# A change to a kernel

A Trainium2 kernel in raw Bass. Each change is traced through the code before it is run; then its result is given, and at the end why.

## The kernel

This version passes the check below. Parts that the changes do not touch are left out, as marked.

~~~python
from contextlib import ExitStack
import concourse.bass as bass
from concourse import mybir
P = 128
ALU = mybir.AluOpType
ACT = mybir.ActivationFunctionType
F32 = mybir.dt.float32
F32R = mybir.dt.float32r
BF16 = mybir.dt.bfloat16
# ... lines 10 to 19 stand in the diff
def sweep(eng, count, ring, low, high, body):
    first, end = 1 - low // ring, (count - high) // ring
    def written_out(i):
        body(i // ring, i % ring, lambda d: 0 <= i + d < count)
    for i in range(-high, first * ring):
        written_out(i)
    with eng.Fori(first, end) as j:
        for s in range(ring):
            body(j, s, lambda d: True)
    for i in range(end * ring, count - low):
        written_out(i)
def sage_kernel(nc, x_in, src_in, dst_in, weights, out):
    N, D = x_in.shape
    E = src_in.shape[0]
    K = D // P
    NODE_TILES = -(-N // P)
    LAST_ROWS = N - (NODE_TILES - 1) * P
    EDGE_TILES = -(-E // P)
    EDGES = EDGE_TILES * P
    EDGE_ROWS = E // EDGE_TILES
# ... lines 40 to 45 stand in the diff
            return ctx.enter_context(nc.sbuf_tensor(name, shape, dt))
        def sem(name):
            return ctx.enter_context(nc.semaphore(name))
        def sems(name, n):
            return [sem(f"{name}{i}") for i in range(n)]
        node_x = nc.dram_tensor("node_x", [NODE_TILES * P, D], F32).ap()
        edge_table = nc.dram_tensor("edge_table", [EDGES + 1, D], F32).ap()
        bank = [ctx.enter_context(nc.psum_tensor(f"bank{i}", [P, 512], F32)) for i in range(8)]
        stage = {m: sb(f"stage_{m}", [P, K, D], F32) for m in "plr"}
        w_high = {m: sb(f"w_high_{m}", [P, K, D], F32R) for m in "plr"}
        w_low = {m: sb(f"w_low_{m}", [P, K, D], F32R) for m in "plr"}
        bias_stage = {m: sb(f"bias_stage_{m}", [P, D], F32) for m in "pl"}
        bias = {m: sb(f"bias_{m}", [P, D], F32) for m in "pl"}
# ... lines 59 to 63 left out
        below = sb("below", [P, P], F32)
# ... lines 65 to 71 stand in the diff
        digit_b = sb("digit_b", [P, P], BF16)
        ident_b = sb("ident_b", [P, P], BF16)
        dst_i = sb("dst_i", [P, EDGE_TILES], I32)
        src_i = sb("src_i", [P, EDGE_TILES], I32)
        hi_i = sb("hi_i", [P, EDGE_TILES], I32)
        lo_i = sb("lo_i", [P, EDGE_TILES], I32)
# ... lines 78 to 84 stand in the diff
        start = sb("start", [P, P], F32)
# ... lines 86 to 89 left out
        rank_in_tile = sb("rank_in_tile", [P, EDGE_TILES], F32)
        rank_i = sb("rank_i", [P, EDGE_TILES], I32)
        rank_hi = sb("rank_hi", [P, EDGE_TILES], F32)
        rank_lo = sb("rank_lo", [P, EDGE_TILES], F32)
        edge_count = sb("edge_count", [P, EDGE_TILES], F32)
        sorted_dst_i = sb("sorted_dst_i", [P, EDGE_TILES], I32)
        sorted_dst = sb("sorted_dst", [P, EDGE_TILES], F32)
        sorted_hi = sb("sorted_hi", [P, EDGE_TILES], F32)
        sorted_lo = sb("sorted_lo", [P, EDGE_TILES], F32)
        sorted_src = sb("sorted_src", [P, EDGE_TILES], I32)
        sorted_share = sb("sorted_share", [P, EDGE_TILES], F32)
        dst_row = sb("dst_row", [P, 1 + EDGES], F32)
        hot = dst_row[:, 1:1 + EDGES].bitcast(BF16).rearrange("p (a t c) -> p a t c", a=2, c=P)
# ... lines 103 to 108 left out
        same = sb("same", [P, EDGE_RING, P], F32R)
        carries = sb("carries", [P, EDGE_RING, P], F32)
        h_pre = sb("h_pre", [P, D], F32)
        h_high = sb("h_high", [P, D], F32R)
        h_low = sb("h_low", [P, D], F32R)
        agg = sb("agg", [P, EDGE_RING, K, P], F32)
        agg_high = sb("agg_high", [P, K, P], F32R)
        agg_low = sb("agg_low", [P, K, P], F32R)
# ... lines 117 to 122 stand in the diff
                words = ring * width // (2 if dt == BF16 else 1)
                view = flat[:, at:at + words].bitcast(dt)
                views.append(view.rearrange("p (s c) -> p s c", s=ring))
                at += words
# ... lines 127 to 148 stand in the diff
        in_rstd = sb("in_rstd", [P, NODE_RING], F32)
# ... lines 150 to 155 left out
        w_loaded = {m: sem(f"w_loaded_{m}") for m in "plr"}
        bias_loaded = {m: sem(f"bias_loaded_{m}") for m in "pl"}
        affine_loaded = sem("affine_loaded")
        w_high_done = {m: sem(f"w_high_done_{m}") for m in "plr"}
        w_low_done = {m: sem(f"w_low_done_{m}") for m in "plr"}
        shift_done = sem("shift_done")
        bias_product = {m: sem(f"bias_product_{m}") for m in "pl"}
        bias_done = {m: sem(f"bias_done_{m}") for m in "pl"}
# ... lines 164 to 169 stand in the diff
        hot_done = sem("hot_done")
        counted = sem("counted")
        prep = sem("prep")
        prep_pe = sem("prep_pe")
        lookup_counts = sem("lookup_counts")
        diag_done = sem("diag_done")
        row_done = sem("row_done")
        hot_t_done = sem("hot_t_done")
        in_tile_done = sem("in_tile_done")
        table_copied = sem("table_copied")
        table_added = sem("table_added")
# ... lines 181 to 189 stand in the diff
        srow_done = sem("srow_done")
        srow_copied = sem("srow_copied")
        owner_ready = sem("owner_ready")
        e_idx = sem("e_idx")
        e_gathered = sems("e_gathered", EDGE_RING)
# ... lines 195 to 203 left out
        e_agg = sem("e_agg")
# ... lines 205 to 233 left out
        def reach(eng, s, value):
            if not isinstance(value, int) or value > 0:
                eng.wait_ge(s, value)
        class Phase:
            def __init__(self, l, count, ring):
                self.l, self.count, self.ring = l, count, ring
            def at(self, j, s, d):
                return j * self.ring + (s + d), (s + d) % self.ring, j + (s + d) // self.ring
            def tiles(self, t):
                return t + (self.l * self.count + 1)
# ... lines 244 to 249 stand in the diff
            return Phase(l, NODE_TILES, NODE_RING)
        def all_edge_rows_stored(eng, l):
            for s in range(EDGE_RING):
                eng.wait_ge(e_stored[s], DMA * (l + 1) * (-(-(EDGE_TILES - s) // EDGE_RING)))
# ... lines 254 to 258 left out
        def _(sp):
# ... lines 260 to 291 left out
            for l in range(LAYERS):
# ... lines 293 to 311 left out
                def move_nodes(j, s, alive):
# ... lines 313 to 318 left out
                    if alive(-2):
                        t, slot, turn = ph.at(j, s, -2)
                        last = isinstance(t, int) and t == NODE_TILES - 1 and l == LAYERS - 1
# ... lines 322 to 325 left out
                    if l == LAYERS - 1 and alive(3):
                        t, slot, turn = ph.at(j, s, 3)
                        rows = P if not isinstance(t, int) or t < NODE_TILES - 1 else LAST_ROWS
                        if not isinstance(t, int) or t >= NODE_RING:
                            sp.wait_ge(n_out, ph.tiles(t - NODE_RING))
                        sp.dma_start(residual[0:rows, slot, :], x_in[bass.ds(t * P, rows), :]
# ... lines 332 to 337 stand in the diff
        def _(pool):
            def triangle(buf, compare, sign=1):
                nc.gpsimd.affine_select(out=buf[:], in_=ones[:], compare_op=compare, fill=0.0, base=0,
                                        pattern=[[sign, P]], channel_multiplier=-sign).then_inc(consts, 1)
            nc.gpsimd.memset(dst_i[:], PAD_NODE).then_inc(pads_done, 1)
            nc.gpsimd.memset(src_i[:], 0).then_inc(pads_done, 1)
            nc.gpsimd.memset(ones[:], 1.0).then_inc(memset_done, 1)
            pool.wait_ge(memset_done, 1)
            triangle(ident, ALU.is_equal)
            triangle(below, ALU.is_gt, -1)
            triangle(above, ALU.is_gt)
            triangle(upto, ALU.is_ge)
            nc.gpsimd.iota(column_no[:], pattern=[[1, P]], base=0, channel_multiplier=0,
# ... lines 351 to 373 stand in the diff
                        return j + (s + d) // ring, (s + d) % ring, j * ring + (s + d)
# ... lines 375 to 424 left out
        def _(pe):
            def split_product(psum, a_high, a_low, m):
                for k in range(K):
                    nc.tensor.matmul(psum, a_low[:, k, :], w_high[m][:, k, :], start=(k == 0), stop=False)
                    nc.tensor.matmul(psum, a_high[:, k, :], w_low[m][:, k, :], start=False, stop=False)
                    last = nc.tensor.matmul(psum, a_high[:, k, :], w_high[m][:, k, :],
                                            start=False, stop=(k == K - 1))
                return last
            def shift_product(m, of, l):
# ... lines 434 to 437 left out
                for k in range(K):
                    last = nc.tensor.matmul(bank[6 if m == "p" else 7][:], shift_cols[:, k, :],
# ... lines 440 to 459 stand in the diff
            nc.tensor.matmul(bank[3][:, 0:P], count_lh[:], above[:], start=True, stop=True
                             ).then_inc(prep_pe, 1)
            pe.wait_ge(prep, 6)
# ... lines 463 to 465 left out
            nc.tensor.matmul(bank[5][:, 0:P], ident[:], start[:], start=True, stop=False,
# ... lines 467 to 519 stand in the diff
                    pe.wait_ge(n_summed, NODE_TILES * l)
                    shift_product("p", "p", l)
# ... lines 522 to 528 stand in the diff
                            pe.wait_ge(in_s_done, t + 1)
                        else:
                            pe.wait_ge(e_gathered[slot], ph.slot(slot, turn))
                        reach(pe, e_xt_low, ph.tiles(t - EDGE_BANKS))
                        for k in range(K):
                            last = nc.tensor.transpose(bank[slot % EDGE_BANKS][:, k * P:(k + 1) * P],
                                                       gathered[:, slot, k * P:(k + 1) * P], ident[:])
                        last.then_inc(e_turned, 1)
                    if alive(-2):
                        t, slot, turn = ph.at(j, s, -2)
                        pe.wait_ge(e_agg_low, ph.tiles(t))
                        reach(pe, e_scaled, ph.tiles(t - EDGE_BANKS))
                        split_product(bank[6 + slot % EDGE_BANKS][:], agg_high, agg_low, "l").then_inc(e_product, 1)
                    if alive(-1):
# ... lines 543 to 554 stand in the diff
                        t, slot, turn = ph.at(j, s, 0)
                        pe.wait_ge(e_xt_low, ph.tiles(t))
# ... lines 557 to 563 stand in the diff
                    if alive(2):
# ... lines 565 to 569 left out
                        reach(pe, n_xt_low, ph.tiles(t - NODE_RING))
                        for k in range(K):
                            last = nc.tensor.transpose(bank[slot][:, k * P:(k + 1) * P],
# ... lines 573 to 582 left out
        def _(act):
            act.wait_ge(consts, CONSTS)
            def high_of(m, l, k):
                act.wait_ge(w_loaded[m], DMA * (l + 1))
                if l and m != "l":
                    act.wait_ge(affine_loaded, 2 * DMA * l)
                    scale = gain[:, k:k + 1]
                else:
                    scale = 1.0
                nc.scalar.activation(w_high[m][:, k, :], stage[m][:, k, :], ACT.Identity, scale=scale
                                     ).then_inc(w_high_done[m], 1)
            for m in "plr":
                for k in range(K):
                    high_of(m, 0, k)
            for m in "pl":
                act.wait_ge(bias_loaded[m], DMA)
                nc.scalar.activation(bias[m][:], bias_stage[m][:], ACT.Identity).then_inc(bias_done[m], 1)
# ... lines 600 to 639 stand in the diff
                                     bias=eps[:]).then_inc(in_s_std, 1)
            def in_centre(t, base, slot, buf):
                act.wait_ge(in_s_off, t + (base + 1))
                nc.scalar.activation(buf[:, slot, :], buf[:, slot, :], ACT.Identity,
                                     bias=in_off[:, slot:slot + 1]).then_inc(in_s_done, 1)
            for l in range(LAYERS):
# ... lines 646 to 649 left out
                def edge_step(j, s, alive):
# ... lines 651 to 662 left out
                    if alive(-2):
# ... lines 664 to 666 left out
                        nc.scalar.activation(edge_out[:, slot, :], bank[6 + slot % EDGE_BANKS][:], ACT.Identity,
                                             scale=sorted_share[:, bass.ds(t, 1)]).then_inc(e_scaled, 1)
                    if alive(-1):
                        t, slot, turn = ph.at(j, s, -1)
                        act.wait_ge(e_agg, ph.tiles(t))
                        reach(act, e_product, ph.tiles(t - 1))
                        nc.scalar.activation(agg_high[:], agg[:, slot], ACT.Identity).then_inc(e_agg_high, 1)
                    if alive(0):
                        t, slot, turn = ph.at(j, s, 0)
# ... lines 676 to 684 stand in the diff
                def node_step(j, s, alive):
                    if alive(2):
                        t, slot, turn = ph.at(j, s, 2)
                        act.wait_ge(n_turned, ph.tiles(t))
                        reach(act, n_product, ph.tiles(t - NODE_RING))
# ... lines 690 to 717 left out
        def _(dve):
# ... lines 719 to 728 left out
            def shifted_bias(m, l):
                dve.wait_ge(bias_loaded[m], DMA * (l + 1))
                dve.wait_ge(bias_product[m], l)
                V.tensor_tensor(bias[m][:], bank[6 if m == "p" else 7][:], bias_stage[m][:], ALU.add
                                ).then_inc(bias_done[m], 1)
            dve.wait_ge(graph_loaded, 2 * DMA)
            V.tensor_scalar(hi_i[:], dst_i[:], 7, None, ALU.arith_shift_right).then_inc(digits, 1)
            V.tensor_scalar(lo_i[:], dst_i[:], 127, None, ALU.bitwise_and).then_inc(digits, 1)
            V.tensor_copy(dst_f[:], dst_i[:]).then_inc(digits, 1)
            dve.wait_ge(digits, 4)
# ... lines 739 to 752 stand in the diff
            dve.wait_ge(prep, 2)
            V.tensor_reduce(tile_start[:], bank[2][:, 0:P], mybir.AxisListType.X, ALU.add).then_inc(prep, 1)
            V.tensor_reduce(column_total[:], count_hl[:], mybir.AxisListType.X, ALU.add).then_inc(prep, 1)
            dve.wait_ge(prep, 4)
            V.tensor_scalar(start[:], bank[3][:, 0:P], tile_start[:], None, ALU.add).then_inc(prep, 1)
            V.tensor_scalar(total_cols[:], ones[:], column_total[:], None, ALU.mult).then_inc(prep, 1)
            for s in range(RANK_RING):
                V.tensor_scalar(lookup[:, s, P:2 * P], count_hl[:], -float(HALF), None, ALU.add).then_inc(lookup_counts, 1)
            dve.wait_ge(prep_pe, 3)
            V.tensor_scalar(has_edges[:], count_lh[:], 0.0, None, ALU.is_gt).then_inc(prep, 1)
            V.tensor_scalar(owner_f[:], bank[4][:, 0:P], -1.0 - BIAS_ROW, None, ALU.add).then_inc(prep, 1)
            dve.wait_ge(prep, 8)
# ... lines 765 to 798 stand in the diff
            dve.wait_ge(rank_digits, 4)
# ... lines 800 to 821 stand in the diff
            V.tensor_copy(sorted_dst[:], field[1]).then_inc(sorted_copied, 1)
            V.reciprocal(sorted_share[:], field[2]).then_inc(sorted_copied, 1)
            dve.wait_ge(sorted_copied, 3)
            V.tensor_scalar(hi_i[:], sorted_dst_i[:], 7, None, ALU.arith_shift_right).then_inc(sorted_copied, 1)
            V.tensor_scalar(lo_i[:], sorted_dst_i[:], 127, None, ALU.bitwise_and).then_inc(sorted_copied, 1)
            dve.wait_ge(sorted_copied, 5)
# ... lines 828 to 846 stand in the diff
                V.bn_aggr(out_mean[:, slot, :], in_s[:, slot, :]).then_inc(done, 1)
# ... lines 848 to 862 left out
            for l in range(LAYERS):
                if l:
# ... lines 865 to 870 stand in the diff
                        in_scale(t, 0, slot)
# ... lines 872 to 877 stand in the diff
                                        ALU.is_equal).then_inc(e_masks, 1)
# ... lines 879 to 885 left out
                    if alive(1):
# ... lines 887 to 890 left out
                        xt_low_of(l, slot, slot % EDGE_BANKS).then_inc(e_xt_low, 1)
# ... lines 892 to 896 left out
                    if alive(-1):
# ... lines 898 to 904 stand in the diff
                            dve.wait_ge(e_masks, ph.tiles(t))
                            for k in range(K):
# ... lines 907 to 913 stand in the diff
                                        ).then_inc(e_agg_low, 1)
                    if alive(0):
                        t, slot, turn = ph.at(j, s, 0)
                        dve.wait_ge(e_projected, ph.tiles(t))
                        reach(dve, e_h_low, ph.tiles(t - 1))
                        if l == 0:
                            dve.wait_ge(in_s_rstd, t + 1)
                            last = V.scalar_tensor_tensor(
                                out=h_pre[:], in0=bank[2 + slot % EDGE_BANKS][:], scalar=in_rstd[:, slot:slot + 1],
                                in1=bias["p"][:], op0=ALU.mult, op1=ALU.add)
                        else:
                            last = V.tensor_tensor(h_pre[:], bank[2 + slot % EDGE_BANKS][:], bias["p"][:], ALU.add)
# ... lines 926 to 1025 left out
        return nc.dram_tensor(name, a.shape, mybir.dt.from_np(a.dtype), kind="ExternalInput").ap()
# ... lines 1027 to 1045 left out
~~~

## The check

Each version is built for the chip and then run in the instruction-level simulator with its race detector on. The run must end, and the outputs must be finite and agree with the reference within bounds. A version can fail by a data race, a semaphore race, a deadlock, NaN or inf, wrong values, a read of memory that it has not written, or a refusal by the build. The simulator fills memory that was never written with NaN and refuses most reads of bytes that still belong to an earlier tile. The race detector takes semaphore waits and drains, with what follows from them, as order. Queue order serves between TensorE's matmuls and transposes, except in the row-tile case below; on another engine it does not order a compute instruction's write after an earlier compute instruction's read, whatever the distance. It also counts as data races, when nothing orders them, two engines on one PSUM bank and 32-partition quadrant, reads included; two matmuls from different row tiles of one tiling mode into one bank and quadrant; and two Pool instructions in which different Q7 cores both read or both write the same 16 partitions, the cores being counted from each operand's start partition. A wait on an engine's compute instruction covers its earlier compute instructions. Most reads of SBUF or PSUM bytes last written under another tensor's name are refused, padding included.

## Change 1, to the kernel above

~~~diff
--- before.py
+++ after.py
@@ -10,10 +10,12 @@
 I32 = mybir.dt.int32
 EPS = 1e-5
 LAYERS = 3
-CONSTS = 14
+CONSTS = 12
 DMA = 16
 RANK_RING = 4
 RANK_BANKS = 2
+CHUNK = 4
+CHUNKS = 2
 EDGE_RING = 4
 EDGE_BANKS = 2
 NODE_RING = 4
@@ -40,6 +42,9 @@
     PAD_NODE = NODE_TILES * P
     BIAS_ROW = EDGES
     HALF = EDGES // 2
+    STEP = CHUNK * CHUNKS
+    STEPS = EDGE_TILES // STEP
+    assert EDGE_TILES % STEP == 0
     assert D == 512 and EDGE_ROWS * EDGE_TILES == E and EDGE_ROWS <= P and NODE_TILES < P and HALF < 4096
     with ExitStack() as ctx:
         def sb(name, shape, dt):
@@ -65,7 +70,6 @@
         above = sb("above", [P, P], F32)
         upto = sb("upto", [P, P], F32)
         column_no = sb("column_no", [P, P], F32)
-        column_no_b = sb("column_no_b", [P, P], BF16)
         partition_no = sb("partition_no", [P, 1], F32)
         eps = sb("eps", [P, 1], F32)
         ones_b = sb("ones_b", [P, P], BF16)
@@ -78,7 +82,7 @@
         dst_f = sb("dst_f", [P, EDGE_TILES], F32)
         hi_f = sb("hi_f", [P, EDGE_TILES], F32)
         lo_f = sb("lo_f", [P, EDGE_TILES], F32)
-        src_f = sb("src_f", [P, EDGE_TILES], F32)
+        edge_values = sb("edge_values", [P, EDGE_TILES, 3], F32)
         count_lh = sb("count_lh", [P, P], F32)
         count_hl = sb("count_hl", [P, P], F32)
         minus_half = sb("minus_half", [P, 1], F32)
@@ -117,6 +121,11 @@
         edge_out = sb("edge_out", [P, EDGE_RING, D], F32)
         xt_high = sb("xt_high", [P, NODE_RING, K, P], F32R)
         xt_low = sb("xt_low", [P, NODE_RING, K, P], F32R)
+        x_tile = sb("x_tile", [P, NODE_RING, D], F32)
+        residual = sb("residual", [P, NODE_RING, D], F32)
+        owner_idx = sb("owner_idx", [P, NODE_RING], I32)
+        edge_row = sb("edge_row", [P, NODE_RING, D], F32)
+        y = sb("y", [P, NODE_RING, D], F32)
         def carve(buf, shapes):
             flat, at, views = buf[:].rearrange(buf_axes[len(buf[:].shape)]), 0, []
             for ring, width, dt in shapes:
@@ -127,22 +136,17 @@
             assert at <= EDGE_RING * D
             return views
         buf_axes = {3: "p a b -> p (a b)", 4: "p a b c -> p (a b c)"}
-        diag_hi, diag_lo, unused = carve(edge_out, [
-            (RANK_RING, P, BF16),
-            (RANK_RING, P, BF16),
+        diag_hi, diag_lo, unused = carve(y, [
+            (STEP, P, BF16),
+            (STEP, P, BF16),
             (3 * RANK_RING, P, BF16)])
         hot_t, lookup = carve(xt_high, [
             (RANK_RING, P, F32R),
             (RANK_RING, 2 * P, F32R)])
-        place, place_tile, placed = carve(agg, [
-            (RANK_RING, P, F32),
-            (RANK_RING, EDGE_TILES, F32),
-            (RANK_RING, 3 * EDGE_TILES, F32)])
-        x_tile = sb("x_tile", [P, NODE_RING, D], F32)
-        residual = sb("residual", [P, NODE_RING, D], F32)
-        owner_idx = sb("owner_idx", [P, NODE_RING], I32)
-        edge_row = sb("edge_row", [P, NODE_RING, D], F32)
-        y = sb("y", [P, NODE_RING, D], F32)
+        place, = carve(agg, [(STEP, P, F32)])
+        place_tile, placed = carve(edge_out, [
+            (STEP, EDGE_TILES, F32),
+            (STEP, 3 * EDGE_TILES, F32)])
         in_stats = sb("in_stats", [P, NODE_RING, 6], F32)
         in_mean = sb("in_mean", [P, NODE_RING, 2], F32)
         in_std = sb("in_std", [P, NODE_RING], F32)
@@ -164,6 +168,7 @@
         bias_stored = sem("bias_stored")
         consts = sem("consts")
         memset_done = sem("memset_done")
+        rows_cleared = sem("rows_cleared")
         pads_done = sem("pads_done")
         graph_loaded = sem("graph_loaded")
         digits = sem("digits")
@@ -181,9 +186,9 @@
         looked_up = sem("looked_up")
         rank_read = sem("rank_read")
         rank_digits = sem("rank_digits")
-        place_done = sem("place_done")
+        place_tile_done = sem("place_tile_done")
         placed_done = sem("placed_done")
-        sorted_tile = sem("sorted_tile")
+        sorted_chunk = sem("sorted_chunk")
         sorted_copied = sem("sorted_copied")
         sorted_ready = sem("sorted_ready")
         sdiag_done = sem("sdiag_done")
@@ -244,6 +249,10 @@
             def slot(self, slot, turn):
                 per_layer = -(-(self.count - slot) // self.ring)
                 return turn * DMA + (self.l * per_layer + 1) * DMA
+        def over_tiles(row, count=CHUNK):
+            return row.rearrange("p (t c) -> p t c", t=1).to_broadcast([P, count, row.shape[1]])
+        def over_columns(values, columns=P):
+            return values.rearrange("p (t c) -> p t c", c=1).to_broadcast([P, values.shape[1], columns])
         def edges(l):
             return Phase(l, EDGE_TILES, EDGE_RING)
         def nodes(l):
@@ -332,6 +341,8 @@
                                      ).then_inc(n_residual[slot], DMA)
                 if l:
                     all_nodes_stored(sp, l - 1)
+                else:
+                    sp.wait_ge(rows_cleared, 2)
                 sweep(sp, NODE_TILES, NODE_RING, -2, 5, move_nodes)
             all_nodes_stored(sp, LAYERS - 1)
         @block.gpsimd
@@ -351,23 +362,41 @@
                            allow_small_or_imprecise_dtypes=True).then_inc(consts, 1)
             nc.gpsimd.iota(partition_no[:], pattern=[[1, 1]], base=0, channel_multiplier=1,
                            allow_small_or_imprecise_dtypes=True).then_inc(consts, 1)
-            pool.wait_ge(consts, 5)
-            nc.gpsimd.tensor_copy(column_no_b[:], column_no[:]).then_inc(consts, 1)
             nc.gpsimd.memset(eps[:], EPS).then_inc(consts, 1)
             nc.gpsimd.memset(ones_b[:], 1.0).then_inc(consts, 1)
             nc.gpsimd.memset(digit_b[:], float(P)).then_inc(consts, 1)
+            nc.gpsimd.memset(minus_half[:], -float(HALF)).then_inc(consts, 1)
             nc.gpsimd.memset(ident_b[:], 0.0).then_inc(memset_done, 1)
             pool.wait_ge(memset_done, 2)
             nc.gpsimd.affine_select(out=ident_b[:], in_=ident_b[:], compare_op=ALU.not_equal, fill=1.0, base=0,
                                     pattern=[[1, P]], channel_multiplier=-1).then_inc(consts, 1)
             nc.gpsimd.memset(minus_half[:], -float(HALF)).then_inc(consts, 1)
-            nc.gpsimd.memset(x_tile[:], 0.0).then_inc(consts, 1)
-            nc.gpsimd.memset(residual[:], 0.0).then_inc(consts, 1)
-            for m in "plr":
+            pool.wait_ge(digits, 6)
+            pool.wait_ge(consts, CONSTS)
+            def diagonals(j, c, first):
+                chunk, slots = j * CHUNKS + c, slice(c * CHUNK, (c + 1) * CHUNK)
+                tiles = bass.ds(chunk * CHUNK, CHUNK)
+                if not first:
+                    pool.wait_ge(row_done, (chunk - (CHUNKS - 1)) * CHUNK)
+                for diag, digit in ((diag_hi, hi_f), (diag_lo, lo_f)):
+                    last = nc.gpsimd.tensor_tensor(diag[:, slots, :], over_tiles(ident_b[:]),
+                                                   over_columns(digit[:, tiles]), ALU.mult)
+                last.then_inc(diag_done, 1)
+            def low_halves(m):
                 for k in range(K):
                     pool.wait_ge(w_high_done[m], k + 1)
                     nc.gpsimd.tensor_tensor(w_low[m][:, k, :], stage[m][:, k, :], w_high[m][:, k, :].bitcast(F32),
                                             ALU.subtract).then_inc(w_low_done[m], 1)
+            for c in range(CHUNKS):
+                diagonals(0, c, True)
+            low_halves("p")
+            low_halves("l")
+            with pool.Fori(1, STEPS) as j:
+                for c in range(CHUNKS):
+                    diagonals(j, c, False)
+            low_halves("r")
+            nc.gpsimd.memset(x_tile[:], 0.0).then_inc(rows_cleared, 1)
+            nc.gpsimd.memset(residual[:], 0.0).then_inc(rows_cleared, 1)
             def indexed(count, ring, ahead, low, copy, issue, also=None):
                 def step(j, s, alive):
                     def tile(d):
@@ -440,20 +469,23 @@
                                             stage[of][:, k, :], start=(k == 0), stop=(k == K - 1))
                 last.then_inc(bias_product[m], 1)
             pe.wait_ge(consts, CONSTS)
-            def count_tile(t, first, last):
-                pe.wait_ge(hot_done, t + 1)
-                hot_hi, hot_lo = (hot[:, a, bass.ds(t, 1), :].rearrange("p t c -> p (t c)") for a in range(2))
-                nc.tensor.matmul(bank[0][:, 0:P], hot_lo, hot_hi, start=first, stop=last, skip_group_check=True)
-                nc.tensor.matmul(bank[1][:, 0:P], hot_hi, hot_lo, start=first, stop=last, skip_group_check=True
-                                 ).then_inc(counted, 1)
-            count_tile(0, True, False)
-            for t in range(1, RANK_RING):
-                count_tile(t, False, False)
-            with pe.Fori(1, EDGE_TILES // RANK_RING - 1) as j:
-                for s in range(RANK_RING):
-                    count_tile(j * RANK_RING + s, False, False)
-            for t in range(EDGE_TILES - RANK_RING, EDGE_TILES):
-                count_tile(t, False, t == EDGE_TILES - 1)
+            def count_chunk(chunk, first, last):
+                pe.wait_ge(hot_done, chunk + 1)
+                for i in range(CHUNK):
+                    t = bass.ds(chunk * CHUNK + i, 1)
+                    hot_hi, hot_lo = (hot[:, a, t, :].rearrange("p t c -> p (t c)") for a in range(2))
+                    start, stop = first and i == 0, last and i == CHUNK - 1
+                    nc.tensor.matmul(bank[0][:, 0:P], hot_lo, hot_hi, start=start, stop=stop, skip_group_check=True)
+                    done = nc.tensor.matmul(bank[1][:, 0:P], hot_hi, hot_lo, start=start, stop=stop,
+                                            skip_group_check=True)
+                done.then_inc(counted, 1)
+            for c in range(CHUNKS):
+                count_chunk(c, c == 0, False)
+            with pe.Fori(1, STEPS - 1) as j:
+                for c in range(CHUNKS):
+                    count_chunk(j * CHUNKS + c, False, False)
+            for c in range(CHUNKS):
+                count_chunk((STEPS - 1) * CHUNKS + c, False, c == CHUNKS - 1)
             pe.wait_ge(prep, 2)
             nc.tensor.matmul(bank[2][:, 0:P], above[:], count_hl[:], start=True, stop=True
                              ).then_inc(prep_pe, 1)
@@ -467,53 +499,44 @@
                              skip_group_check=True).then_inc(table_added, 1)
             def rank_step(j, s, alive):
                 if alive(1):
-                    t, slot = j * RANK_RING + (s + 1), (s + 1) % RANK_RING
-                    pe.wait_ge(diag_done, t + 1)
+                    t, slot = j * STEP + (s + 1), (s + 1) % STEP
+                    if slot % CHUNK == 0:
+                        pe.wait_ge(diag_done, j * CHUNKS + ((s + 1) // CHUNK + 1))
                     reach(pe, in_tile_done, t - 1)
+                    reach(pe, hot_t_done, t - 1)
                     row = bank[slot % RANK_BANKS]
+                    hot_hi = hot[:, 0, bass.ds(t, 1), :].rearrange("p t c -> p (t c)")
                     nc.tensor.matmul(row[:, 0:P], ones_b[:], diag_lo[:, slot, :], start=True, stop=False)
                     nc.tensor.matmul(row[:, 0:P], digit_b[:], diag_hi[:, slot, :], start=False, stop=True)
-                    nc.tensor.matmul(row[:, P:2 * P], ones_b[:], diag_hi[:, slot, :], start=True,
-                                     stop=True).then_inc(row_done, 1)
+                    nc.tensor.matmul(row[:, P:2 * P], hot_hi, ident_b[:], start=True, stop=True
+                                     ).then_inc(row_done, 1)
                 if alive(0):
-                    t, slot = j * RANK_RING + s, s
+                    t, slot = j * STEP + s, s % RANK_RING
+                    pe.wait_ge(table_copied, t + 1)
+                    hot_hi, hot_lo = (hot[:, a, bass.ds(t, 1), :].rearrange("p t c -> p (t c)") for a in range(2))
+                    nc.tensor.matmul(bank[5][:, 0:P], hot_hi, hot_lo, start=False,
+                                     stop=False, skip_group_check=True).then_inc(table_added, 1)
                     pe.wait_ge(hot_t_done, t + 1)
-                    pe.wait_ge(table_copied, t + 1)
                     reach(pe, rank_read, t - 1)
                     nc.tensor.matmul(bank[2 + slot % RANK_BANKS][:, 0:2 * P], hot_t[:, slot, :],
                                      lookup[:, slot, :], start=True, stop=True
                                      ).then_inc(looked_up, 1)
-                    hot_hi, hot_lo = (hot[:, a, bass.ds(t, 1), :].rearrange("p t c -> p (t c)") for a in range(2))
-                    nc.tensor.matmul(bank[5][:, 0:P], hot_hi, hot_lo, start=False,
-                                     stop=False, skip_group_check=True).then_inc(table_added, 1)
-            sweep(pe, EDGE_TILES, RANK_RING, 0, 1, rank_step)
-            def sort_tile(j, s, first, last):
-                t = j * RANK_RING + s
-                pe.wait_ge(place_done, t + 1)
-                pe.wait_ge(placed_done, t + 1)
-                nc.tensor.matmul(bank[4][:, 0:3 * EDGE_TILES], place[:, s, :],
-                                 placed[:, s, :], start=first, stop=last,
-                                 skip_group_check=True).then_inc(sorted_tile, 1)
-            for s in range(RANK_RING):
-                sort_tile(0, s, s == 0, False)
-            with pe.Fori(1, EDGE_TILES // RANK_RING - 1) as j:
-                for s in range(RANK_RING):
-                    sort_tile(j, s, False, False)
-            for s in range(RANK_RING):
-                sort_tile(EDGE_TILES // RANK_RING - 1, s, False, s == RANK_RING - 1)
-            def spread_tile(j, s, first):
-                t = j * RANK_RING + s
-                pe.wait_ge(sdiag_done, t + 1)
-                if not first or s >= RANK_BANKS:
-                    pe.wait_ge(srow_copied, t - 1)
-                nc.tensor.matmul(bank[6 + s % RANK_BANKS][:, 0:P], ones_b[:], diag_lo[:, s, :], start=True, stop=False)
-                nc.tensor.matmul(bank[6 + s % RANK_BANKS][:, 0:P], digit_b[:], diag_hi[:, s, :], start=False, stop=True
-                                 ).then_inc(srow_done, 1)
-            for s in range(RANK_RING):
-                spread_tile(0, s, True)
-            with pe.Fori(1, EDGE_TILES // RANK_RING) as j:
-                for s in range(RANK_RING):
-                    spread_tile(j, s, False)
+            sweep(pe, EDGE_TILES, STEP, 0, 1, rank_step)
+            def sort_chunk(j, c, first, last):
+                pe.wait_ge(placed_done, j * CHUNKS + (c + 1))
+                for i in range(CHUNK):
+                    slot = c * CHUNK + i
+                    done = nc.tensor.matmul(bank[4][:, 0:3 * EDGE_TILES], place[:, slot, :], placed[:, slot, :],
+                                            start=first and i == 0, stop=last and i == CHUNK - 1,
+                                            skip_group_check=True)
+                done.then_inc(sorted_chunk, 1)
+            for c in range(CHUNKS):
+                sort_chunk(0, c, c == 0, False)
+            with pe.Fori(1, STEPS - 1) as j:
+                for c in range(CHUNKS):
+                    sort_chunk(j, c, False, False)
+            for c in range(CHUNKS):
+                sort_chunk(STEPS - 1, c, False, c == CHUNKS - 1)
             for l in range(LAYERS):
                 ph = edges(l)
                 if l:
@@ -522,7 +545,17 @@
                     shift_product("l", "r", l)
                 for m in "pl":
                     pe.wait_ge(w_low_done[m], K * (l + 1))
+                def sum_bank(slot):
+                    return bank[4 if l == 0 else 4 + slot % EDGE_BANKS]
                 def edge_step(j, s, alive):
+                    if l == 0 and alive(2):
+                        t, slot, turn = ph.at(j, s, 2)
+                        pe.wait_ge(sdiag_done, t + 1)
+                        reach(pe, srow_copied, t - (EDGE_RING - 1))
+                        cols = slice(slot * P, (slot + 1) * P)
+                        nc.tensor.matmul(bank[5][:, cols], ones_b[:], diag_lo[:, slot, :], start=True, stop=False)
+                        nc.tensor.matmul(bank[5][:, cols], digit_b[:], diag_hi[:, slot, :], start=False, stop=True
+                                         ).then_inc(srow_done, 1)
                     if alive(1):
                         t, slot, turn = ph.at(j, s, 1)
                         if l == 0:
@@ -543,12 +576,12 @@
                         t, slot, turn = ph.at(j, s, -1)
                         pe.wait_ge(e_masks, ph.tiles(t))
                         pe.wait_ge(e_h_low, ph.tiles(t))
-                        reach(pe, e_agg, ph.tiles(t - EDGE_BANKS))
+                        reach(pe, e_agg, ph.tiles(t - (1 if l == 0 else EDGE_BANKS)))
                         for k in range(K):
                             cols = slice(k * P, (k + 1) * P)
-                            nc.tensor.matmul(bank[4 + slot % EDGE_BANKS][:, cols], h_low[:, cols], same[:, slot, :],
+                            nc.tensor.matmul(sum_bank(slot)[:, cols], h_low[:, cols], same[:, slot, :],
                                              start=True, stop=False)
-                            last = nc.tensor.matmul(bank[4 + slot % EDGE_BANKS][:, cols], h_high[:, cols],
+                            last = nc.tensor.matmul(sum_bank(slot)[:, cols], h_high[:, cols],
                                                     same[:, slot, :], start=False, stop=True)
                         last.then_inc(e_summed, 1)
                     if alive(0):
@@ -557,7 +590,7 @@
                         reach(pe, e_h_pre, ph.tiles(t - EDGE_BANKS))
                         split_product(bank[2 + slot % EDGE_BANKS][:], xt_high[:, slot], xt_low[:, slot], "p"
                                       ).then_inc(e_projected, 1)
-                sweep(pe, EDGE_TILES, EDGE_RING, -2, 1, edge_step)
+                sweep(pe, EDGE_TILES, EDGE_RING, -2, 2 if l == 0 else 1, edge_step)
                 ph = nodes(l)
                 pe.wait_ge(w_low_done["r"], K * (l + 1))
                 def node_step(j, s, alive):
@@ -600,40 +633,20 @@
             act.wait_ge(digits, 6)
             act.wait_ge(lookup_counts, RANK_RING)
             def rank_step(j, s, alive):
-                if alive(2):
-                    t, slot = j * RANK_RING + (s + 2), (s + 2) % RANK_RING
-                    reach(act, row_done, t - (RANK_RING - 1))
-                    nc.scalar.activation(diag_hi[:, slot, :], ident_b[:], ACT.Identity, scale=hi_f[:, bass.ds(t, 1)])
-                    nc.scalar.activation(diag_lo[:, slot, :], ident_b[:], ACT.Identity, scale=lo_f[:, bass.ds(t, 1)]
-                                         ).then_inc(diag_done, 1)
                 if alive(0):
-                    t, slot = j * RANK_RING + s, s
+                    t, slot = j * STEP + s, s % RANK_RING
                     act.wait_ge(table_added, t + 1)
                     reach(act, looked_up, t - (RANK_RING - 1))
                     nc.scalar.activation(lookup[:, slot, 0:P], bank[5][:, 0:P], ACT.Identity, bias=minus_half[:]
                                          ).then_inc(table_copied, 1)
-            sweep(act, EDGE_TILES, RANK_RING, 0, 2, rank_step)
-            def bring(j, s, first):
-                t = j * RANK_RING + s
-                act.wait_ge(place_done, t + 1)
-                if not first:
-                    act.wait_ge(sorted_tile, t - (RANK_RING - 1))
-                for i, values in ((1, dst_f), (2, edge_count)):
-                    last = nc.scalar.activation(placed[:, s, i * EDGE_TILES:(i + 1) * EDGE_TILES], place_tile[:, s, :], ACT.Identity,
-                                                scale=values[:, bass.ds(t, 1)])
-                last.then_inc(placed_done, 1)
-            for s in range(RANK_RING):
-                bring(0, s, True)
-            with act.Fori(1, EDGE_TILES // RANK_RING) as j:
-                for s in range(RANK_RING):
-                    bring(j, s, False)
-            def copy_row(t, bank_no):
-                act.wait_ge(srow_done, t + 1)
-                nc.scalar.activation(dst_row[:, bass.ds(t * P + 1, P)], bank[bank_no][:, 0:P], ACT.Identity
-                                     ).then_inc(srow_copied, 1)
-            with act.Fori(0, EDGE_TILES // RANK_RING) as j:
-                for s in range(RANK_RING):
-                    copy_row(j * RANK_RING + s, 6 + s % RANK_BANKS)
+                if alive(1):
+                    t, slot = j * STEP + (s + 1), (s + 1) % RANK_RING
+                    act.wait_ge(row_done, t + 1)
+                    reach(act, looked_up, t - (RANK_RING - 1))
+                    nc.scalar.activation(hot_t[:, slot, :], bank[slot % RANK_BANKS][:, P:2 * P], ACT.Identity
+                                         ).then_inc(hot_t_done, 1)
+            sweep(act, EDGE_TILES, STEP, 0, 1, rank_step)
+            act.wait_ge(sorted_copied, 7)
             def in_std_of(t, base, slot):
                 act.wait_ge(in_s_mean, t + (base + 1))
                 nc.scalar.activation(in_std[:, slot:slot + 1], in_mean[:, slot, 1:2], ACT.Sqrt,
@@ -676,9 +689,21 @@
                         act.wait_ge(e_h_pre, ph.tiles(t))
                         reach(act, e_summed, ph.tiles(t - 1))
                         nc.scalar.activation(h_high[:], h_pre[:], ACT.Relu).then_inc(e_h_high, 1)
+                    if l == 0 and alive(1):
+                        t, slot, turn = ph.at(j, s, 1)
+                        act.wait_ge(srow_done, t + 1)
+                        nc.scalar.activation(dst_row[:, bass.ds(t * P + 1, P)], bank[5][:, slot * P:(slot + 1) * P],
+                                             ACT.Identity).then_inc(srow_copied, 1)
+                    if l == 0 and alive(3):
+                        t, slot, turn = ph.at(j, s, 3)
+                        reach(act, srow_done, t - (EDGE_RING - 1))
+                        nc.scalar.activation(diag_hi[:, slot, :], ident_b[:], ACT.Identity,
+                                             scale=sorted_hi[:, bass.ds(t, 1)])
+                        nc.scalar.activation(diag_lo[:, slot, :], ident_b[:], ACT.Identity,
+                                             scale=sorted_lo[:, bass.ds(t, 1)]).then_inc(sdiag_done, 1)
                     if l and isinstance(j, int) and 0 <= j * EDGE_RING + s < K:
                         high_of("r", l, j * EDGE_RING + s)
-                sweep(act, EDGE_TILES, EDGE_RING, -2, 2 if l == 0 else 1, edge_step)
+                sweep(act, EDGE_TILES, EDGE_RING, -2, 3 if l == 0 else 1, edge_step)
                 act.wait_ge(e_projected, EDGE_TILES * (l + 1))
                 act.wait_ge(e_product, EDGE_TILES * (l + 1))
                 ph = nodes(l)
@@ -739,14 +764,14 @@
             V.tensor_copy(hi_f[:], hi_i[:]).then_inc(digits, 1)
             V.tensor_copy(lo_f[:], lo_i[:]).then_inc(digits, 1)
             dve.wait_ge(digits, 6)
-            with dve.Fori(0, EDGE_TILES // RANK_RING) as j:
-                for s in range(RANK_RING):
-                    t = bass.ds(j * RANK_RING + s, 1)
+            with dve.Fori(0, STEPS) as j:
+                for c in range(CHUNKS):
+                    t = bass.ds(j * STEP + c * CHUNK, CHUNK)
                     for a, digit in enumerate((hi_f, lo_f)):
-                        last = V.tensor_scalar(hot[:, a, t, :].rearrange("p t c -> p (t c)"), column_no_b[:],
-                                               digit[:, t], None, ALU.is_equal)
+                        last = V.tensor_tensor(hot[:, a, t, :], over_tiles(column_no[:]), over_columns(digit[:, t]),
+                                               ALU.is_equal)
                     last.then_inc(hot_done, 1)
-            dve.wait_ge(counted, EDGE_TILES)
+            dve.wait_ge(counted, STEPS * CHUNKS)
             V.tensor_copy(count_lh[:], bank[0][:, 0:P]).then_inc(prep, 1)
             V.tensor_copy(count_hl[:], bank[1][:, 0:P]).then_inc(prep, 1)
             dve.wait_ge(prep_pe, 2)
@@ -765,34 +790,33 @@
             V.tensor_tensor(owner_f2[:], owner_f[:], has_edges[:], ALU.mult).then_inc(prep, 1)
             dve.wait_ge(prep, 9)
             V.tensor_scalar(owner[:], owner_f2[:], float(BIAS_ROW), None, ALU.add).then_inc(owner_ready, 1)
-            V.tensor_copy(src_f[:], src_i[:]).then_inc(prep, 1)
+            V.tensor_copy(edge_values[:, :, 0], src_i[:]).then_inc(prep, 1)
+            V.tensor_copy(edge_values[:, :, 1], dst_f[:]).then_inc(prep, 1)
             def rank_step(j, s, alive):
                 if alive(1):
-                    t, slot = j * RANK_RING + (s + 1), (s + 1) % RANK_RING
-                    col = bass.ds(t, 1)
+                    t, slot = j * STEP + (s + 1), (s + 1) % RANK_RING
                     dve.wait_ge(row_done, t + 1)
-                    reach(dve, looked_up, t - (RANK_RING - 1))
-                    V.tensor_scalar(hot_t[:, slot, :], bank[slot % RANK_BANKS][:, P:2 * P], partition_no[:], None,
-                                    ALU.is_equal).then_inc(hot_t_done, 1)
-                    V.scalar_tensor_tensor(out=unused[:, slot, :], in0=bank[slot % RANK_BANKS][:, 0:P], scalar=dst_f[:, col],
-                                           in1=below[:], op0=ALU.is_equal, op1=ALU.mult,
-                                           accum_out=rank_in_tile[:, col]).then_inc(in_tile_done, 1)
+                    V.scalar_tensor_tensor(out=unused[:, slot, :], in0=bank[slot % RANK_BANKS][:, 0:P],
+                                           scalar=dst_f[:, bass.ds(t, 1)], in1=below[:], op0=ALU.is_equal,
+                                           op1=ALU.mult, accum_out=rank_in_tile[:, bass.ds(t, 1)]
+                                           ).then_inc(in_tile_done, 1)
                 if alive(0):
-                    t, slot = j * RANK_RING + s, s
+                    t, slot = j * STEP + s, s % RANK_RING
                     col = bass.ds(t, 1)
                     dve.wait_ge(looked_up, t + 1)
                     for i, found in enumerate((rank_start, edge_count)):
                         last = V.scalar_tensor_tensor(
-                            out=unused[:, (1 + i) * RANK_RING + slot, :], in0=bank[2 + slot % RANK_BANKS][:, i * P:(i + 1) * P], scalar=1.0,
+                            out=unused[:, (1 + i) * RANK_RING + slot, :],
+                            in0=bank[2 + slot % RANK_BANKS][:, i * P:(i + 1) * P], scalar=1.0,
                             in1=hot[:, 1, col, :].rearrange("p t c -> p (t c)"), op0=ALU.mult, op1=ALU.mult,
                             accum_out=found[:, col])
                     last.then_inc(rank_read, 1)
-            sweep(dve, EDGE_TILES, RANK_RING, 0, 1, rank_step)
+            sweep(dve, EDGE_TILES, STEP, 0, 1, rank_step)
             dve.wait_ge(rank_read, EDGE_TILES)
-            dve.wait_ge(prep, 10)
+            dve.wait_ge(prep, 11)
             V.scalar_tensor_tensor(out=rank_i[:], in0=rank_start[:], scalar=float(HALF), in1=rank_in_tile[:],
                                    op0=ALU.add, op1=ALU.add).then_inc(rank_digits, 1)
-            V.tensor_scalar(edge_count[:], edge_count[:], float(HALF), None, ALU.add).then_inc(rank_digits, 1)
+            V.tensor_scalar(edge_values[:, :, 2], edge_count[:], float(HALF), None, ALU.add).then_inc(rank_digits, 1)
             dve.wait_ge(rank_digits, 2)
             V.tensor_scalar(hi_i[:], rank_i[:], 7, None, ALU.arith_shift_right).then_inc(rank_digits, 1)
             V.tensor_scalar(lo_i[:], rank_i[:], 127, None, ALU.bitwise_and).then_inc(rank_digits, 1)
@@ -800,22 +824,28 @@
             V.tensor_copy(rank_hi[:], hi_i[:]).then_inc(rank_digits, 1)
             V.tensor_copy(rank_lo[:], lo_i[:]).then_inc(rank_digits, 1)
             dve.wait_ge(rank_digits, 6)
-            def find_place(j, s, first):
-                t = j * RANK_RING + s
+            def bring(j, c, first):
+                chunk, slots = j * CHUNKS + c, slice(c * CHUNK, (c + 1) * CHUNK)
+                t = bass.ds(j * STEP + c * CHUNK, CHUNK)
                 if not first:
-                    dve.wait_ge(sorted_tile, t - (RANK_RING - 1))
-                V.tensor_scalar(placed[:, s, 0:EDGE_TILES], column_no[:, 0:EDGE_TILES], rank_hi[:, bass.ds(t, 1)],
-                                src_f[:, bass.ds(t, 1)], ALU.is_equal, ALU.mult)
-                V.tensor_scalar(place_tile[:, s, :], column_no[:, 0:EDGE_TILES], rank_hi[:, bass.ds(t, 1)], None,
+                    dve.wait_ge(sorted_chunk, chunk - (CHUNKS - 1))
+                V.tensor_tensor(place_tile[:, slots, :], over_tiles(column_no[:, 0:EDGE_TILES]),
+                                over_columns(rank_hi[:, t], EDGE_TILES), ALU.is_equal).then_inc(place_tile_done, 1)
+                V.tensor_tensor(place[:, slots, :], over_tiles(column_no[:]), over_columns(rank_lo[:, t]),
                                 ALU.is_equal)
-                V.tensor_scalar(place[:, s, :], column_no[:], rank_lo[:, bass.ds(t, 1)], None, ALU.is_equal
-                                ).then_inc(place_done, 1)
-            for s in range(RANK_RING):
-                find_place(0, s, True)
-            with dve.Fori(1, EDGE_TILES // RANK_RING) as j:
-                for s in range(RANK_RING):
-                    find_place(j, s, False)
-            dve.wait_ge(sorted_tile, EDGE_TILES)
+                dve.wait_ge(place_tile_done, chunk + 1)
+                V.tensor_tensor(
+                    placed[:, slots, :].rearrange("p t (v c) -> p t v c", v=3),
+                    place_tile[:, slots, :].rearrange("p t (v c) -> p t v c", v=1)
+                    .to_broadcast([P, CHUNK, 3, EDGE_TILES]),
+                    edge_values[:, t, :].rearrange("p t (v c) -> p t v c", c=1)
+                    .to_broadcast([P, CHUNK, 3, EDGE_TILES]), ALU.mult).then_inc(placed_done, 1)
+            for c in range(CHUNKS):
+                bring(0, c, True)
+            with dve.Fori(1, STEPS) as j:
+                for c in range(CHUNKS):
+                    bring(j, c, False)
+            dve.wait_ge(sorted_chunk, STEPS * CHUNKS)
             field = [bank[4][:, i * EDGE_TILES:(i + 1) * EDGE_TILES] for i in range(3)]
             V.tensor_copy(sorted_src[:], field[0]).then_inc(sorted_ready, 1)
             V.tensor_copy(sorted_dst_i[:], field[1]).then_inc(sorted_copied, 1)
@@ -828,19 +858,6 @@
             V.tensor_copy(sorted_hi[:], hi_i[:]).then_inc(sorted_copied, 1)
             V.tensor_copy(sorted_lo[:], lo_i[:]).then_inc(sorted_copied, 1)
             dve.wait_ge(sorted_copied, 7)
-            def spread(j, s, first):
-                t = j * RANK_RING + s
-                if not first:
-                    dve.wait_ge(srow_done, t - (RANK_RING - 1))
-                for buf, digit in ((diag_hi, sorted_hi), (diag_lo, sorted_lo)):
-                    last = V.tensor_scalar(buf[:, s, :], ident_b[:], digit[:, bass.ds(t, 1)], None, ALU.mult)
-                last.then_inc(sdiag_done, 1)
-            for s in range(RANK_RING):
-                spread(0, s, True)
-            with dve.Fori(1, EDGE_TILES // RANK_RING) as j:
-                for s in range(RANK_RING):
-                    spread(j, s, False)
-            dve.wait_ge(srow_copied, EDGE_TILES)
             def stats(buf, out_stats, slot, done):
                 V.bn_stats(out_stats[:, slot, :], buf[:, slot, :]).then_inc(done, 1)
             def moments(out_mean, in_s, slot, done):
@@ -865,6 +882,8 @@
                     shifted_bias("l", l)
                     shifted_bias("p", l)
                 ph = edges(l)
+                def sum_bank(slot):
+                    return bank[4 if l == 0 else 4 + slot % EDGE_BANKS]
                 def edge_step(j, s, alive):
                     if l == 0 and alive(1):
                         t, slot, turn = ph.at(j, s, 1)
@@ -872,6 +891,8 @@
                     if alive(0):
                         t, slot, turn = ph.at(j, s, 0)
                         reach(dve, e_summed, ph.tiles(t - EDGE_RING))
+                        if l == 0:
+                            dve.wait_ge(srow_copied, t + 1)
                         row = dst_row[:, bass.ds(t * P + 1, P)]
                         V.tensor_scalar(same[:, slot, :], row, sorted_dst[:, bass.ds(t, 1)], None, ALU.is_equal)
                         V.tensor_scalar(carries[:, slot, :], row, dst_row[:, bass.ds(t * P, 1)], None,
@@ -898,7 +919,7 @@
                         t, slot, turn = ph.at(j, s, -1)
                         dve.wait_ge(e_summed, ph.tiles(t))
                         if isinstance(t, int) and t == 0:
-                            V.tensor_copy(agg[:, slot].rearrange("p k m -> p (k m)"), bank[4 + slot % EDGE_BANKS][:]
+                            V.tensor_copy(agg[:, slot].rearrange("p k m -> p (k m)"), sum_bank(slot)[:]
                                           ).then_inc(e_agg, 1)
                         else:
                             dve.wait_ge(e_agg, ph.tiles(t - 1))
@@ -907,7 +928,7 @@
                                 last = V.scalar_tensor_tensor(
                                     out=agg[:, slot, k, :], in0=carries[:, slot, :],
                                     scalar=agg[:, (slot - 1) % EDGE_RING, k, P - 1:P],
-                                    in1=bank[4 + slot % EDGE_BANKS][:, k * P:(k + 1) * P], op0=ALU.mult, op1=ALU.add)
+                                    in1=sum_bank(slot)[:, k * P:(k + 1) * P], op0=ALU.mult, op1=ALU.add)
                             last.then_inc(e_agg, 1)
                         dve.wait_ge(e_agg_high, ph.tiles(t))
                         V.tensor_tensor(agg_low[:], agg[:, slot], agg_high[:].bitcast(F32), ALU.subtract
~~~

### Trace

1. Hunks, in the diff's order.
- `CONSTS` 14 to 12; `CHUNK = 4`, `CHUNKS = 2`, so `STEP = 8` and `STEPS = EDGE_TILES // 8`.
- `column_no_b` removed; `src_f` becomes `edge_values` [P, EDGE_TILES, 3].
- `x_tile`, `residual`, `owner_idx`, `edge_row`, `y` allocated earlier. `diag_hi`, `diag_lo`, `unused` carved from `y`, `place` from `agg`, `place_tile` and `placed` from `edge_out`.
- New semaphores `rows_cleared`, `place_tile_done`, `sorted_chunk`; broadcast helpers `over_tiles`, `over_columns`.
- SP waits `rows_cleared >= 2` before the layer 0 node sweep.
- Pool: drops the `column_no_b` copy, adds a second `minus_half` memset, builds the diagonals, clears `x_tile` and `residual` last.
- PE: counting and sorting by chunk; `rank_step` transposes `hot_hi` into `row[:, P:2 * P]`; spreading moves into the layer 0 edge sweep on `bank[5]`; `sum_bank` is `bank[4]` in layer 0.
- ACT: copies `hot_t` from `bank[slot % RANK_BANKS]`; sorted diagonals and `dst_row` copies move into the edge sweep.
- DVE: chunked `hot`, `edge_values`, `bring`; `hot_t` and `spread` removed; waits `srow_copied` per tile.

2. Count of `consts`. Old: four triangles, two iotas, `column_no_b`, `eps`, `ones_b`, `digit_b`, `ident_b`, `minus_half`, `x_tile`, `residual` give 14, which matches the old constant. New: 4 + 2 + `eps`, `ones_b`, `digit_b` = 9, the first `minus_half` 10, `ident_b` 11, the second `minus_half` 12. `pool.wait_ge(consts, CONSTS)` at 12 is reachable and needs every increment. The removed `pool.wait_ge(consts, 5)` guarded only the removed copy.

3. Space in the carves. `words = ring * width // (2 if dt == BF16 else 1)`, limit `EDGE_RING * D` = 2048.
- `y`: 512 + 512 + 12·128/2 = 768, total 1792, inside.
- `agg`: 8·128 = 1024, inside.
- `edge_out`: 8·ET + 8·3·ET = 32·ET words, with ET = EDGE_TILES. `HALF < 4096` gives EDGES < 8192, so ET ≤ 63, and with ET % 8 == 0, ET ≤ 56: at most 1792 words. The value of E is not printed, so `EDGE_TILES % STEP == 0` cannot be checked; the old loops only needed a multiple of 4.

4. Two writes of `minus_half` on Pool. Order in code: `memset(minus_half)`, `memset(ident_b).then_inc(memset_done, 1)`, `pool.wait_ge(memset_done, 2)`, `affine_select`, `memset(minus_half)`. Is the second write ordered after the first? A wait on an engine's compute instruction covers its earlier compute instructions, and the wait at 2 is on the `ident_b` memset, which follows the first `minus_half` write. That wait orders them.

5. Pool `diagonals`. Chunk 0 writes slots 0..3, chunk 1 slots 4..7, after `digits >= 6` and `consts >= 12`. Chunk 2 rewrites slots 0..3 behind `row_done >= (2 - 1) * 4 = 4`, the row matmuls of tiles 0..3, the last readers. PE waits `diag_done >= j * 2 + (s + 1) // 4 + 1`: tile 0 (j = -1, s = 7) gives -2 + 2 + 1 = 1; tile 4 gives 2; tile 8 gives 3. These match. All three operands start at partition 0, so each Q7 core stays on its own 16 partitions. The Trainium skill does not say whether Pool accepts zero-step broadcast operands of mixed dtype.

6. Counting. `hot_done` rises once per chunk after both halves; PE waits `chunk + 1`; `counted` totals `STEPS * CHUNKS`, the DVE wait. `start` is set only at chunk 0, i = 0, once per bank 0 and bank 1. Consistent.

7. PE `rank_step`, bank 0 and 1 reuse. Tile t writes `bank[t % 2]`, last used by tile t - 2. `in_tile_done >= t - 1` covers the DVE read of tile t - 2, and `hot_t_done >= t - 1` covers the ACT read. In `row`, the group on columns 0:P has stopped before the `start=True` on P:2P clears the bits, and the data stays. `hot_hi.T @ ident_b` yields the same one-hot transpose that the old `is_equal` against `partition_no` built. The writer side is ordered.

8. The readers of that bank. In the old code DVE alone read both halves. Now:
- ACT: `act.wait_ge(row_done, t + 1)`, `reach(act, looked_up, t - (RANK_RING - 1))`, then reads `bank[slot % RANK_BANKS][:, P:2 * P]`.
- DVE: `dve.wait_ge(row_done, t + 1)`, then reads `bank[slot % RANK_BANKS][:, 0:P]`.
Both use `slot = (s + 1) % RANK_RING`, so both name bank t % 2, on all 128 partitions. Does any wait separate them?
- Tile 0: ACT's earlier waits include `digits >= 6`, `lookup_counts >= 4`, `row_done >= 1`; `reach` with -3 emits nothing. `lookup_counts` is raised by DVE instructions before its rank sweep. DVE's earlier waits include `prep >= 9` and `row_done >= 1`. DVE never waits `hot_t_done`; ACT never waits `in_tile_done`. So `in_tile_done` 1 and `hot_t_done` 1 both hang from `row_done >= 1` alone.
- Tile 5, bank 1: ACT first waits `table_added >= 5` and `looked_up >= 2`, and `row_done >= 6` implies `in_tile_done >= 4`, tile 3. DVE first waited `looked_up >= 4` in the previous step, implying `hot_t_done >= 4`, tile 3. Neither reaches tile 5.
- The last tile has the same two waits on `row_done >= ET`.
The Trainium skill, in PSUM — Partial Sum Buffer, states that a ScalarE read and a VectorE read of one bank and quadrant collide even at disjoint columns, and the check counts two engines on one bank and quadrant as a race, reads included. The pair is unordered at every tile, first on bank 0 at tile 0.

9. Bank 5 in the rank sweep. ACT reads after `table_added >= t + 1`; PE adds tile t after `table_copied >= t + 1`. Moving the add ahead of the lookup keeps that alternation.

10. Sorting. `bring` for chunk 2 waits `sorted_chunk >= 1`, the matmuls that read slots 0..3. `place_tile_done >= chunk + 1` orders the same-engine read; `placed_done` covers the earlier `place` write. `prep`: 9 + 2 copies = 11, matching `dve.wait_ge(prep, 11)`. `edge_values[:, :, 2]` is covered by `rank_digits >= 2`.

11. Bank 5 in the layer 0 edge sweep. PE writes tile t at columns `slot * P` after `srow_copied >= t - 3`, the copy of tile t - 4. ACT reads tile 0 (columns 0:128) after `srow_done >= 1`; PE writes tile 1 (columns 128:256) with `reach` value -2, no wait. All four slots lie in one bank. Between PE steps for tiles 0 and 1 no other branch is alive (i = -2, then i = -1 with `alive(2)` first). But ACT's copy of tile 0 first waits `e_turned >= 1`, which PE raises after writing tile 1, and PE's write of tile 2 waits `sdiag_done >= 3`, which ACT raises after that copy, so this pair is ordered.

12. `y` and `rows_cleared`. `y` is read as diagonals until the last `srow_done`; the lines that first write `y` in the node phase are left out. `sum_bank` reuse in layer 0 waits `e_agg` of tile t - 1, fitting a single bank.

13. Weighing. The semaphore counts of steps 2, 5, 6 and 10 agree and no wait cycle appears in the printed lines. Open build questions are the assert on `STEP` and the Pool broadcast operands. The unordered ACT and DVE reads of bank 0 at rank tile 0 (step 8) hold on every schedule and come first. The run should be stopped by a data race on PSUM.

Verdict before the run: it fails with a data race (chance of passing: 4 in 100).

### Result

The version failed with a data race.

~~~text
PsumBankConflict: PSUM bank conflict (core 0): DVE READ(bank0) and the earlier Activation READ(bank0) both use PSUM bank 0, partitions 0-31, and nothing orders them: the earlier instruction is Activation instruction #15 and engine DVE is only synchronized with Activation instructions through #0.
Prior Instruction I-5766 : ACT Activation wait:S[row_done]>=1 out=[dt.float32r@xt_high_set:[[2048, 128], [1, 128]]] in=[dt.float32@bank0_set+128:[[512, 128], [1, 128]], 0, 1, 0] func=ActivationFunctionType.Identity  update:S[hot_t_done]++1
Current Instruction I-7441 : DVE TensorScalarPtr wait:S[row_done]>=1 out=[dt.bfloat16@y_set+2048:[[4096, 128], [1, 128]], dt.float32@rank_in_tile_set:[[40, 128], [1, 1]]] in=[dt.float32@bank0_set:[[512, 128], [1, 128]], dt.float32@dst_f_set:[[40, 128], [1, 1]], dt.float32@below_set:[[128, 128], [1, 128]]] op0=AluOpType.is_equal reverse0=False op1=AluOpType.mult reverse1=False apply_transpose=False is_tensor_scalar_addr=False is_scalar_tensor_tensor=True is_tensor_tensor_scan=False negate_second_output=False  update:S[in_tile_done]++1
~~~

## Trying a fix

Step 8 found it: Activation #15, raising hot_t_done, and the DVE read raising in_tile_done share bank0 behind row_done>=1 alone; DVE knows Activation only through #0. A repair can order those readers. The `bank[5]` accesses of step 11 need no cure of their own; the patch changes their wait too.

~~~diff
--- before.py
+++ after.py
@@ -549,8 +549,8 @@
                     return bank[4 if l == 0 else 4 + slot % EDGE_BANKS]
                 def edge_step(j, s, alive):
-                    if l == 0 and alive(2):
-                        t, slot, turn = ph.at(j, s, 2)
+                    if l == 0 and alive(1):
+                        t, slot, turn = ph.at(j, s, 1)
                         pe.wait_ge(sdiag_done, t + 1)
-                        reach(pe, srow_copied, t - (EDGE_RING - 1))
+                        reach(pe, srow_copied, t)
                         cols = slice(slot * P, (slot + 1) * P)
                         nc.tensor.matmul(bank[5][:, cols], ones_b[:], diag_lo[:, slot, :], start=True, stop=False)
@@ -591,5 +591,5 @@
                         split_product(bank[2 + slot % EDGE_BANKS][:], xt_high[:, slot], xt_low[:, slot], "p"
                                       ).then_inc(e_projected, 1)
-                sweep(pe, EDGE_TILES, EDGE_RING, -2, 2 if l == 0 else 1, edge_step)
+                sweep(pe, EDGE_TILES, EDGE_RING, -2, 1, edge_step)
                 ph = nodes(l)
                 pe.wait_ge(w_low_done["r"], K * (l + 1))
@@ -642,5 +642,5 @@
                 if alive(1):
                     t, slot = j * STEP + (s + 1), (s + 1) % RANK_RING
-                    act.wait_ge(row_done, t + 1)
+                    act.wait_ge(in_tile_done, t + 1)
                     reach(act, looked_up, t - (RANK_RING - 1))
                     nc.scalar.activation(hot_t[:, slot, :], bank[slot % RANK_BANKS][:, P:2 * P], ACT.Identity
~~~

DVE reads each rank row before ACT; PE's hot_t_done wait then protects reuse. On bank 5, PE writes tile t only after tiles through t - 1 are copied. Deadlock is the new risk: keeping alive(2) would wait for an ACT copy behind e_h_pre of the same step. With alive(1), that copy belongs to ACT's previous step, which PE already fed. Left-out lines and later, unreached phases keep some doubt. Chance of passing: 84 in 100.

The patched version passed the check.

The run confirms that the two patched waits satisfy the check without a deadlock; the patched version was not run on a chip. The patch cures the ACT and DVE pair of step 8; the `bank[5]` hunks were not tested alone. It gives up the overlap of a tile's ACT and DVE row reads. A DVE wait on `hot_t_done` could order the first pair instead.

## Why change 1 failed

The deciding rule is stated by the check, the message and the Trainium skill, PSUM — Partial Sum Buffer: two engines on one bank and quadrant collide, reads and disjoint columns included. By that page a chip raises an error and readers mostly get wrong data, so on a chip the results can be wrong whenever the two reads overlap. Before the change DVE alone read both halves. The same rule covers PE's write beside ACT's read on `bank[5]`, but there `e_turned` and `sdiag_done` order the two.

The trace in hindsight. Step 8 decided the failing run.

The results settle the open doubts of steps 3 and 5. The stride in `rank_in_tile_set:[[40, 128], [1, 1]]` gives EDGE_TILES = 40, so STEPS = 5 and `edge_out` holds 32·40 = 1280 of 2048 words. The build accepted the Pool broadcast operands, and the patched version passed the check with them; no version was run on a chip. Step 12 rested on left-out node-phase lines, which the patched version leaves unchanged and which passed with it.

To carry over. When a change moves a PSUM read to another engine, or packs ring slots into columns of one bank, list every engine that touches the same 32-partition quadrant of that bank and find the wait that separates each pair of accesses by two different engines. Disjoint columns and read against read do not make the pair safe. Before tightening such a wait, check that the awaited instruction does not itself stand behind work that comes after the wait.
